# A change to a kernel

A Trainium2 kernel in raw Bass. Each change is traced through the code before it is run; then its result is given, and at the end why.

## The inputs

From the reference program:

~~~python
kernel_name = 'mk_prb_d2_jaxref_r4_139f95'
~~~

The reference program's inputs, by name, type and shape:

~~~text
L0_attn_x: float32 [4, 1024, 256]
L0_attn_W_qkv: float32 [256, 768]
L0_attn_b_qkv: float32 [768]
L0_attn_W_out: float32 [256, 256]
L0_attn_b_out: float32 [256]
L0_ffn_Wq: float32 [256, 256]
L0_ffn_routers: float32 [255, 256]
L0_ffn_leaf_keys: float32 [256, 256]
L0_ffn_leaf_values: float32 [256, 256]
L0_ffn_Wout_w: float32 [256, 256]
L0_ffn_Wout_b: float32 [256]
L1_attn_W_kqv: float32 [256, 768]
L1_attn_b_kqv: float32 [768]
L1_attn_W_o: float32 [256, 256]
L1_attn_b_o: float32 [256]
L1_ffn_router_w: float32 [256, 8]
L1_ffn_gate_w: float32 [8, 256, 256]
L1_ffn_up_w: float32 [8, 256, 256]
L1_ffn_down_w: float32 [8, 256, 256]
L1_ffn_shared_gate_w: float32 [256, 512]
L1_ffn_shared_up_w: float32 [256, 512]
L1_ffn_shared_down_w: float32 [512, 256]
~~~

## The kernel

This version passes the check below. Parts that the changes do not touch are left out, as marked.

~~~python
from contextlib import ExitStack
import concourse.bass as bass
from concourse import mybir
F32 = mybir.dt.float32
BF16 = mybir.dt.bfloat16
F32R = mybir.dt.float32r
ACT = mybir.ActivationFunctionType
ALU = mybir.AluOpType
AX = mybir.AxisListType
P = 128
B, T, D = 4, 1024, 256
N = B * T
NT = N // P
TB = T // P
KD = D // P
H, DK = 16, 16
NODE = 255
DEPTH = 8
E, ES = 8, 2
EA = E + ES
FF = 256
C = 512
NC_ = T // C
EPS = 1e-5
SCALE = 1.0 / DK ** 0.5
NEG = -1.0e30
LOWEST = -3.0e38
HP = 7
G4 = 4
NG = H // G4
PAIRS = [(0, 0), (0, 1), (1, 0), (1, 1), (0, 2), (2, 0)]
ROWS = len(PAIRS) * DK
ROWS_M = ROWS + 3
class Steps:
    def __init__(self, eng, sem):
        self.eng, self.sem, self.at, self.n, self.outer = eng, sem, 0, 0, []
    def did(self, instruction):
        instruction.then_inc(self.sem, 1)
        self.n += 1
        self.eng.wait_ge(self.sem, self.at + self.n)
    def enter(self, i, per):
        self.outer.append((self.at, self.n))
        self.at, self.n = self.at + self.n + i * per, 0
    def leave(self, count, per):
        assert self.n == per, (self.n, per)
        self.at, self.n = self.outer.pop()
        self.n += count * per
def spread(main, other):
    merged, k = [], 0
    for i, item in enumerate(main):
        merged.append(item)
        upto = len(other) * (i + 1) // len(main)
        merged += other[k:upto]
        k = upto
    return merged
steps = [(qc, kt) for qc in range(NC_) for kt in range(4 * (qc + 1))]
units = [(hh, i, part) for hh in range(G4) for i in range(TB) for part in range(1 + (i >= 4))]
NS_, NU = len(steps), len(units)
AT = NU // 8
KQ_ORDER = [0, 2, 1, 3]
NV = NC_ * EA
NQ = 2 * NV
def outputs(first, end):
    return [(e, 0, j - lag) for j in range(first, end + 1) for e, lag in (("O1", 0), ("O3", 1), ("O2", 0), ("O4", 1))
            if first <= j - lag < end]
def attention_order():
    order = [("A", 0, u) for u in range(NU)] + [("N", 0, 0), ("NT", 0, 0), ("R", 0, 0)]
    early = outputs(0, TB // 2)
    pending = None
    for g in range(NG):
        order += [("S0", g, 0), ("S1", g, 0)]
        for t in range(NS_):
            found = []
            if g + 1 < NG:
                found = [("A", g + 1, u) for u in range(AT * t, min(NU, AT * t + AT))]
                if AT * t < NU <= AT * t + AT:
                    found.append(("N", g + 1, 0))
            more = t + 1 < NS_
            order += found[0:2] + [("S0", g, t + 1)] * more + found[2:3] + [("S1", g, t + 1)] * more
            order += found[3:4] + [("PV", g, t)] + found[4:]
            if pending:
                order.append(pending)
                pending = None
            if AT * (t - 1) < NU <= AT * t and g + 1 < NG:
                order.append(("NT", g + 1, 0))
            if g + 1 == NG and t >= 5:
                order += early[:3]
                del early[:3]
            if t + 1 == NS_ or steps[t + 1][0] != steps[t][0]:
                order.append(("CE", g, steps[t][0]))
                pending = ("CT", g, steps[t][0])
            if g == 0 and t == 0:
                order.append(("STATS", 0, 0))
            if g == 0 and t == 2:
                order.append(("RT", 0, 0))
    return order + early + [pending] + outputs(TB // 2, TB)
def tile_order():
    order = [(e, 0) for e in ("T0", "T1", "T1L", "T2", "T3")]
    for j in range(TB):
        back, more = j > 0, j + 1 < TB
        for e in ("H0", "K0", "H1", "K0L", "H2", "K1", "T0", "K1A", "H3", "T1", "H4", "H5", "T1L", "H6",
                  "T2", "H7", "H8", "T3", "H9", "H10"):
            if e[0] == "H":
                order.append((e, j))
            elif e[0] == "K" and back:
                order.append((e, j - 1))
            elif e[0] == "T" and more:
                order.append((e, j + 1))
    return order + [(e, TB - 1) for e in ("K0", "K0L", "K1", "K1A")]
def expert_order():
    order = []
    for q in range(NQ + 2):
        for e, lag in (("G", 0), ("X", 1), ("U", 0), ("D", 2), ("M", 0)):
            if 0 <= q - lag < NQ:
                order.append((e, q - lag))
    return order
ATTENTION, TILES, EXPERTS = attention_order(), tile_order(), expert_order()
BOTH = spread(EXPERTS, TILES)
USES = [e for e in TILES if e[0] in ("T1", "T2", "T3", "K0", "K1")]
TILE_USE = {e: n for n, e in enumerate(USES)}
LAST_READ = {"T1": "xlow_ready", "T2": "half_ready", "T3": "tanh_done", "K0": "clow_ready", "K1": "x2_done"}
OWN = [(HP, HP + (H - HP + 1) // 2), (HP + (H - HP + 1) // 2, H)]
SHARE = [(0, 3), (3, 5), (5, HP)]
def output_banks(u):
    if u <= TB // 2:
        return 0, 1, u
    return (0, 3)[u % 2], (1, 4)[u % 2], u - 1
def q_span(qc, kt):
    first = max(qc * C, kt * P)
    return first, (qc + 1) * C - first
def build(nc, x, w_qkv, b_qkv, w_out, b_out0, wq, routersT, leafT, woutT, wout_b, w_kqv, b_kqv, b_kq, w_o,
          b_o, router_w, w_gate, w_up, w_down, out):
    ctx = ExitStack()
    with ctx:
        def sb(name, shape, dt=F32):
            return ctx.enter_context(nc.sbuf_tensor(name, shape, dt))
        xs = sb("xs", [P, NT, D])
        wqkv_r = sb("wqkv_r", [P, 2, KD, 3 * D], F32R)
        rq_r = sb("rq_r", [P, 2, KD, D], F32R)
        wout_r = sb("wout_r", [P, 2, KD, D], F32R)
        lw_r = sb("lw_r", [P, 2, KD, D], F32R)
        wkqv_r = sb("wkqv_r", [P, 2, KD, 3 * D], F32R)
        wo_r = sb("wo_r", [P, 2, KD, D], F32R)
        rw_r = sb("rw_r", [P, 2, KD, E], F32R)
        rw_s = sb("rw_s", [P, KD, E])
        bias_r = sb("bias_r", [2, 6 * D], F32R)
        BQKV, BOUT, BV, BO = 0, 3 * D, 4 * D, 5 * D
        ones_r = sb("ones_r", [2, P], F32R)
        bkq = sb("bkq", [P, 4])
        ident = sb("ident", [P, P])
        identb = sb("identb", [P, P], BF16)
        mask_n = sb("mask_n", [P, P], BF16)
        mask_t = sb("mask_t", [P, P], BF16)
        one = sb("one", [P, 1])
        pause = sb("pause", [P, 1])
        idle = sb("idle", [P, 3])
        half = sb("half", [P, TB])
        st = sb("st", [P, 2 * TB, 6])
        mv = sb("mv", [P, 2 * TB, 2])
        var = sb("var", [P, 2 * TB])
        rstd = sb("rstd", [P, 2 * TB])
        xbT = sb("xbT", [P, 2, KD, T], F32R)
        nmp = sb("nmp", [P, G4, TB, 2])
        nm = sb("nm", [P, TB, G4])
        nmr = sb("nmr", [P, TB, G4])
        nmb = sb("nmb", [P, TB, G4], BF16)
        ns = sb("ns", [P, TB, 3, G4])
        rc = sb("rc", [P, G4, G4])
        LG = sb("LG", [P, TB, E])
        LP = sb("LP", [P, TB, E])
        CMB = sb("CMB", [P, TB, E])
        lmax = sb("lmax", [P, TB])
        lsum = sb("lsum", [P, TB])
        top8 = sb("top8", [P, TB, 8])
        rep8 = sb("rep8", [P, TB, 8])
        xn2 = [sb(f"xn2_{i}", [P, D]) for i in range(2)]
        AREA = 26944
        base = nc.sbuf_base
        arena = sb("arena", [P, AREA])
        free, pieces = [0], []
        def take(shape, dt=F32, rows=P):
            words = 1
            for n in shape:
                words *= n
            if dt == BF16:
                words //= 2
            pieces.append(nc.alloc_sbuf_tensor_at(f"piece{len(pieces)}", [rows, *shape], dt, offset=base + 4 * free[0]))
            free[0] += (words + 7) // 8 * 8
            assert free[0] <= AREA, free[0]
            return pieces[-1][(slice(None),) * (1 + len(shape))]
        parts = take([4, 3, T], BF16)
        QS = [take([G4, T], BF16) for _ in range(2)]
        KS = [take([G4, T], BF16) for _ in range(2)]
        rest_at, free[0] = free[0], 0
        QS.append(take([G4, T], BF16))
        KS.append(take([G4, T], BF16))
        assert free[0] <= 4 * 3 * T // 2
        free[0] = 4 * 3 * T // 2 + G4 * T // 2
        cT = [take([2, KD, P], F32R) for _ in range(2)]
        free[0] = rest_at
        pt_at = free[0]
        PT = [take([G4, C]) for _ in range(2)]
        vaug = take([TB, H, 32])
        ctxN = take([TB, D])
        CA = take([C])
        NR = take([T], BF16, rows=3 * G4)
        cT8 = take([T], rows=E)
        free[0] = pt_at
        XF = [take([C]) for _ in range(2)]
        RR = take([C])
# ... lines 211 to 214 left out
        SG = [take([C]) for _ in range(2)]
        HS = [take([C]) for _ in range(2)]
        HF = [take([C]) for _ in range(2)]
        h_at = free[0]
        HR = [take([2, C], F32R) for _ in range(4)]
        tiles_at = free[0]
        free[0] = h_at
        YT = take([KD, NC_, C])
# ... lines 223 to 247 left out
        PS = ctx.enter_context(nc.psum_tensor("PS", [P, 8, C], F32))
        ACC, TILE = 3, 7
        scr_parts = nc.dram_tensor("scr_parts", (4, P, 3, T), BF16).ap()
        scr_ones = nc.dram_tensor("scr_ones", (3 * G4, T), BF16).ap()
        scr_cmb = nc.dram_tensor("scr_cmb", (EA, T), F32).ap()
        scr_w = nc.dram_tensor("scr_w", (EA, P, 2, KD, 3 * FF), F32).ap()
        s = {name: ctx.enter_context(nc.semaphore(name)) for name in (
# ... lines 255 to 260 left out
            "aug_ready ln_ready lnT_done bhigh_ready blow2_ready kq_done kq_evac parts_ready "
            "parts_stored v_done v_evac lshifted lprobs_ready cmb_ready cmbT_done cmbT_ready "
            "cmb_stored stack0 stack1 stack2 neg0 neg1 neg2 a_scored a_maxed ns_ready nsT_done nr_ready "
            "s_scored p_ready pv_done c_evac ctxT_done cn_done woT_done wohigh_ready wolow_ready "
            "wo_done wo_added "
# ... lines 266 to 271 left out
        def W(eng, name, b, per, c):
            if c > 0:
                eng.wait_ge(s[name] if isinstance(name, str) else name, b * per + c)
        block = ctx.enter_context(nc.Block())
        @block.sync
        def _(sp):
# ... lines 278 to 305 left out
            def attention(b):
                def store_parts(n):
                    W(sp, "parts_ready", b, 8, 4 * n + 4)
                    for blk in KQ_ORDER[2 * n:2 * n + 2]:
                        sp.dma_start(scr_parts[blk], parts[:, blk, :, :]).then_inc(s["parts_stored"], 16)
                def load_stack(g):
                    if g % 2 == 0:
                        W(sp, "parts_stored", b, 64, 32 * (g // 2) + 32)
                    W(sp, "pv_done", b, NG * NS_, NS_ * (g - 2))
                    p0 = (g % 2) * G4 * DK
                    for dst, base, side in ((KS, 0, 1), (QS, 2, 0)):
                        for r, pair in enumerate(PAIRS):
                            src = scr_parts[base + g // 2, p0:p0 + G4 * DK, pair[side], :]
                            sp.dma_start(dst[g % 3][r * DK:(r + 1) * DK, :, :],
                                         src.rearrange("(h d) t -> d h t", d=DK)).then_inc(stack[g % 3], 16)
                    if g < 3:
                        sp.dma_start(KS[g][ROWS:ROWS_M, :, :], scr_ones.rearrange("(p h) t -> p h t", h=G4)).then_inc(stack[g], 16)
                def load_neg(g):
                    W(sp, "nr_ready", b, 2 * NG, 2 * g + 2)
                    for p in range(3):
                        sp.dma_start(QS[g % 3][ROWS + p:ROWS + p + 1, :, :], NR[p * G4:(p + 1) * G4, :]).then_inc(neg[g % 3], 16)
                store_parts(0)
                load_stack(0)
# ... lines 329 to 338 left out
            def load_cb(e, slot):
                src = scr_cmb[bass.ds(e, 1), :].partition_broadcast(P).rearrange("p o t -> p (o t)")
                sp.dma_start(cb[slot], src).then_inc(ec[slot], 16)
            def experts(b):
                W(sp, "pv_done", b, NG * NS_, NG * NS_)
                W(sp, "cmb_stored", b, 16, 16)
                for e in range(2):
                    load_cb(e, e)
                for e in range(2, EA):
                    W(sp, "hf_ready", b, NQ, 4 * (e - 1))
                    load_cb(e, e % 2)
                W(sp, "y_added", b, TB, TB)
                ov = out.rearrange("(b n p) d -> b p n d", p=P, b=B)
                sp.dma_start(ov[bass.ds(b, 1), :, :, :].rearrange("o p n d -> p (o n) d"),
                             xs[:, bass.ds(b * TB, TB), :]).then_inc(s["stored"], 16)
# ... lines 354 to 362 left out
        def _(pool):
            G = nc.gpsimd
# ... lines 365 to 372 left out
            step.did(G.memset(half[:, :], -0.5))
            step.did(G.memset(mask_n[:, :], 0.0))
            step.did(G.memset(mask_t[:, :], 0.0))
            step.did(G.affine_select(out=mask_n[:, :], in_=mask_n[:, :], compare_op=ALU.is_ge, fill=NEG,
                                     base=0, pattern=[[-1, P]], channel_multiplier=1))
            step.did(G.affine_select(out=mask_t[:, :], in_=mask_t[:, :], compare_op=ALU.is_ge, fill=NEG,
                                     base=0, pattern=[[1, P]], channel_multiplier=-1))
            G.tensor_scalar(identb[:, :], ident[:, :], 1.0, None, ALU.mult).then_inc(s["const_done"], 1)
            def power(n, sl):
                pool.wait_ge(s["var_ready"], n)
                lo = sl * TB
                G.tensor_tensor(rstd[:, lo:lo + TB], var[:, lo:lo + TB], half[:, :], ALU.pow).then_inc(s["rstd_ready"], 1)
            def tile(kind, j, bt):
                if kind[0] != "H":
                    return
                h, sl, g = int(kind[1:]), j % 2, gates[j % 2]
                q, k, v = (qkv[sl][:, :, i, :] for i in range(3))
                if h < len(SHARE):
                    a, z = SHARE[h]
                    if h == 0:
                        W(pool, "qkv_ready", bt, TB, j + 1)
                        W(pool, "part_reduced", bt, 2 * TB, 2 * j)
                    i = G.tensor_tensor(prod[:, a:z, :, :], q[:, a:z, :].unsqueeze(2).to_broadcast([P, z - a, H, DK]),
                                        k.unsqueeze(1).to_broadcast([P, z - a, H, DK]), ALU.mult)
                    if h == len(SHARE) - 1:
                        i.then_inc(s["mulp_done"], 1)
                levels = {3: range(0, 5), 4: range(5, 6), 5: range(6, 7), 9: range(7, 8)}.get(h, ())
                for l in levels:
# ... lines 401 to 406 left out
                    if l == DEPTH - 1:
                        W(pool, "backT_done", bt, TB, j - 1)
                    to = leaf[sl] if l == DEPTH - 1 else tree[l].rearrange("p (n c) -> p n c", c=2)
                    step.did(G.tensor_tensor(to[:, :, 1], tree[l - 1], g[:, m - 1:2 * m - 1], ALU.mult))
                    i = G.tensor_tensor(to[:, :, 0], tree[l - 1], to[:, :, 1], ALU.subtract)
                    if l < DEPTH - 1:
                        step.did(i)
                    else:
                        i.then_inc(s["leaf_ready"], 1)
                if 6 <= h < 6 + len(SHARE):
                    a, z = SHARE[h - 6]
                    if h == 6:
                        W(pool, "probs_ready", bt, TB, j + 1)
                        W(pool, "part_reduced", bt, 2 * TB, 2 * j + 1)
                    i = G.tensor_tensor(prod[:, a:z, :, :], prob[:, a:z, :].unsqueeze(2).to_broadcast([P, z - a, DK, H]),
                                        v.rearrange("p g d -> p d g").unsqueeze(1).to_broadcast([P, z - a, DK, H]), ALU.mult)
                    if h - 6 == len(SHARE) - 1:
                        i.then_inc(s["mulp_done"], 1)
            def expert(kind, q, b):
                if kind != "M":
                    return
                v = q // 2
                e, c = divmod(v, 2)
                if q % 4 == 2 and 2 <= e + 1 < EA:
                    W(pool, "y_done", b, NQ, 4 * e)
                    rest(2)
                    load_weights(e + 1)
                if v % 2 == 0 and q % 2 == 0:
                    W(pool, ec[e % 2], b, 16 * 5, 16 * (e // 2 + 1))
                W(pool, "hs_ready", b, NQ, q + 1)
                W(pool, "hlow_ready", b, NQ, q - 1)
                G.tensor_tensor(HF[q % 2], HS[q % 2], cb[e % 2][:, c * C:(c + 1) * C], ALU.mult).then_inc(s["hf_ready"], 1)
            def rest(i):
                G.tensor_tensor(idle[:, i:i + 1], one[:, :], one[:, :], ALU.mult)
            def load_weights(e):
                G.dma_start(ww[e % 2], scr_w[e]).then_inc(ew[e % 2], 16)
            def both(b, events):
                for kind, n in events:
                    if kind[0] in "THK":
                        tile(kind, n, b + 1)
                    else:
                        expert(kind, n, b)
            def start(b):
                W(pool, "ln_ready", b, TB, 1)
                rest(0)
                G.memset(vaug[:, :, :, DK:32], 1.0).then_inc(s["aug_ready"], 1)
                W(pool, "pv_done", b, NG * NS_, 3 * NS_)
                rest(1)
                for e in range(2):
                    load_weights(e)
# ... lines 457 to 475 left out
        def _(dve):
            V = nc.vector
            step = Steps(dve, s["d_step"])
            def low(to, whole, high):
                return V.tensor_tensor(to, whole, high.bitcast(F32), ALU.subtract)
            def norm_stats(tile0, sl, first=0):
                lo = sl * TB
                V.memset(pause[:, :], 0.0)
                for j in range(first, TB):
                    i = V.bn_stats(st[:, lo + j, :], xs[:, tile0 + j, :])
                step.did(i)
                V.memset(pause[:, :], 0.0)
                for j in range(TB):
                    i = V.bn_aggr(mv[:, lo + j, :], st[:, lo + j, :])
                step.did(i)
                V.tensor_scalar(var[:, lo:lo + TB], mv[:, lo:lo + TB, 1], EPS, None, ALU.add).then_inc(s["var_ready"], 1)
            V.memset(nmp[:, :, :, :], LOWEST)
            V.memset(rep8[:, :, :], -1.0)
            dve.wait_ge(s["x_loaded"], 16)
# ... lines 495 to 505 left out
            def tile(kind, j, bt):
                sl = j % 2
                q, k, v = (qkv[sl][:, :, i, :] for i in range(3))
                def scores(a, z):
                    return V.tensor_tensor(prod[:, a:z, :, :], q[:, a:z, :].unsqueeze(2).to_broadcast([P, z - a, H, DK]),
                                           k.unsqueeze(1).to_broadcast([P, z - a, H, DK]), ALU.mult)
                def values(a, z):
                    return V.tensor_tensor(prod[:, a:z, :, :], prob[:, a:z, :].unsqueeze(2).to_broadcast([P, z - a, DK, H]),
                                           v.rearrange("p g d -> p d g").unsqueeze(1).to_broadcast([P, z - a, DK, H]), ALU.mult)
                def summed(a, z):
                    return V.tensor_reduce(att[:, a:z, :], prod[:, a:z, :, :], AX.X, ALU.add)
                if kind == "T0":
                    W(dve, "xT_done", bt, TB, j - 1)
# ... lines 519 to 533 left out
                elif kind in ("H4", "H10"):
                    n = 2 * j + 1 + (kind == "H10")
                    W(dve, "mulp_done", bt, 2 * TB, n)
                    summed(0, HP).then_inc(s["part_reduced"], 1)
                    W(dve, "part_reduced", bt, 2 * TB, n)
                    if kind == "H10":
                        W(dve, "backT_done", bt, TB, j - 1)
                        V.tensor_tensor(ctx0[sl], att, mx.unsqueeze(2).to_broadcast([P, H, DK]), ALU.mult).then_inc(s["ctx_ready"], 1)
                elif kind == "H5":
                    step.did(V.tensor_reduce(mx, att, AX.X, ALU.max))
                    V.tensor_tensor(att, att, mx.unsqueeze(2).to_broadcast([P, H, H]), ALU.subtract).then_inc(s["shifted"], 1)
                elif kind == "H6":
                    W(dve, "probs_ready", bt, TB, j + 1)
                    step.did(V.tensor_reduce(sums, prob, AX.X, ALU.add))
                    V.reciprocal(mx, sums)
                    if j > 0:
                        V.bn_stats(st[:, TB + j - 1, :], xs[:, bt * TB + (j - 1), :])
                    step.did(values(*OWN[0]))
                elif kind == "H7":
                    step.did(values(*OWN[1]))
                elif kind == "H8":
                    summed(*OWN[0])
                elif kind == "H9":
                    summed(*OWN[1])
                elif kind == "K0L":
                    W(dve, "chigh_ready", bt, TB, j + 1)
                    i = low(clT[sl][:, 1, :, :], PS[:, TILE, :].rearrange("p (k t) -> p k t", k=4), clT[sl][:, 0, :, :])
                    i.then_inc(s["clow_ready"], 1)
                elif kind == "K1A":
                    W(dve, "out_done", bt, TB, j + 1)
                    V.tensor_tensor(xs[:, bt * TB + j, :], PS[:, TILE, 0:D], xs[:, bt * TB + j, :], ALU.add).then_inc(s["x2_done"], 1)
            def expert(kind, q, b):
                if kind == "M":
                    W(dve, "silu_done", b, NQ, q + 1)
                    W(dve, "gu_done", b, 2 * NQ, 2 * q + 2)
                    W(dve, "hf_ready", b, NQ, q - 1)
                    V.tensor_tensor(HS[q % 2], SG[q % 2], PS[:, (2 * q + 1) % 3, :], ALU.mult).then_inc(s["hs_ready"], 1)
                elif kind == "X":
                    W(dve, "hhigh_ready", b, NQ, q + 1)
                    low(HR[q % 4][:, 1, :], HF[q % 2], HR[q % 4][:, 0, :]).then_inc(s["hlow_ready"], 1)
            def both(b, events):
                for kind, n in events:
                    if kind[0] in "THK":
                        tile(kind, n, b + 1)
                    else:
                        expert(kind, n, b)
                for j in range(TB):
                    W(dve, "yT_done", b, TB, j + 1)
                    V.tensor_tensor(xs[:, b * TB + j, :], PS[:, j % 2, 0:D], xs[:, b * TB + j, :], ALU.add).then_inc(s["y_added"], 1)
            def attention(b, more):
                dve.wait_ge(s["x2_done"], b * TB + TB)
                norm_stats(b * TB, 1, TB - 1)
                dve.wait_ge(s["rstd_ready"], b * 2 + 2)
                for j in range(TB):
                    W(dve, "lnT_done", b, TB, j - 1)
                    V.tensor_scalar(xn2[j % 2][:, :], xs[:, b * TB + j, :], mv[:, TB + j, 0:1], rstd[:, TB + j:TB + j + 1],
                                    ALU.subtract, ALU.mult).then_inc(s["ln_ready"], 1)
                    if j >= 1:
                        low_xb(b, j - 1)
                low_xb(b, TB - 1)
                for u in range(8):
                    blk, c = KQ_ORDER[u // 2], u % 2
                    to = [parts[:, blk, p, c * C:(c + 1) * C] for p in range(3)]
                    W(dve, "kq_evac", b, 8, u + 1)
                    step.did(V.tensor_copy(to[0], XF[u % 2]))
                    step.did(V.tensor_tensor(RR, XF[u % 2], to[0], ALU.subtract))
                    step.did(V.tensor_copy(to[1], RR))
                    V.tensor_tensor(to[2], RR, to[1], ALU.subtract).then_inc(s["parts_ready"], 1)
                    if u < 7:
                        W(dve, "parts_ready", b, 8, u + 1)
                for kind, g, u in ATTENTION:
                    if kind == "A":
                        hh, i, part = units[u]
                        w = min(C, (i + 1) * P - part * C)
                        W(dve, "a_scored", b, NG * NU, g * NU + u + 1)
                        V.tensor_reduce(nmp[:, hh, i, part:part + 1], PS[:, u % 2, 0:w], AX.X, ALU.max).then_inc(s["a_maxed"], 1)
                    elif kind == "N":
                        W(dve, "a_maxed", b, NG * NU, (g + 1) * NU)
                        W(dve, "nsT_done", b, 2 * NG, 2 * g)
                        step.did(V.tensor_reduce(nm[:, :, :].rearrange("p i h -> p h i"), nmp[:, :, :, :], AX.X, ALU.max))
                        step.did(V.tensor_scalar(nm[:, :, :], nm[:, :, :], -1.0, None, ALU.mult))
                        step.did(V.tensor_copy(nmb[:, :, :], nm[:, :, :]))
                        V.tensor_copy(ns[:, :, 0, :], nmb[:, :, :])
                        step.did(V.tensor_tensor(nmr[:, :, :], nm[:, :, :], nmb[:, :, :], ALU.subtract))
                        step.did(V.tensor_copy(nmb[:, :, :], nmr[:, :, :]))
                        V.tensor_copy(ns[:, :, 1, :], nmb[:, :, :])
                        V.tensor_tensor(ns[:, :, 2, :], nmr[:, :, :], nmb[:, :, :], ALU.subtract).then_inc(s["ns_ready"], 1)
                    elif kind == "STATS":
                        if more:
                            norm_stats((b + 1) * TB, 0)
                    elif kind == "R":
                        W(dve, "v_evac", b, TB, TB)
                        step.did(V.tensor_reduce(lmax[:, :], LG[:, :, :], AX.X, ALU.max))
                        V.tensor_tensor(LP[:, :, :], LG[:, :, :], lmax[:, :].unsqueeze(2).to_broadcast([P, TB, E]),
                                        ALU.subtract).then_inc(s["lshifted"], 1)
                        W(dve, "lprobs_ready", b, 1, 1)
                        step.did(V.tensor_reduce(lsum[:, :], LP[:, :, :], AX.X, ALU.add))
                        step.did(V.reciprocal(lmax[:, :], lsum[:, :]))
                        step.did(V.tensor_tensor(LP[:, :, :], LP[:, :, :], lmax[:, :].unsqueeze(2).to_broadcast([P, TB, E]), ALU.mult))
                        V.memset(pause[:, :], 0.0)
                        for j in range(TB):
                            i = V.max(top8[:, j, :], LP[:, j, :])
                        step.did(i)
                        step.did(V.tensor_copy(rep8[:, :, 0:2], top8[:, :, 0:2]))
                        V.memset(pause[:, :], 0.0)
                        for j in range(TB):
                            i = V.match_replace(out=CMB[:, j, :], in_to_replace=rep8[:, j, :], in_values=LP[:, j, :], imm_value=0.0)
                        step.did(i)
                        V.tensor_tensor(CMB[:, :, :], LP[:, :, :], CMB[:, :, :], ALU.subtract).then_inc(s["cmb_ready"], 1)
                    elif kind == "CT":
                        k = 2 * g + u
                        W(dve, "ctxT_done", b, 2 * NG, k + 1)
                        got = PS[:, 2, :].rearrange("p (q h e) -> p q h e", q=4, h=G4)
                        step.did(V.reciprocal(rc[:, :, :], got[:, :, :, DK]))
                        V.tensor_tensor(ctxN[:, 4 * u:4 * u + 4, g * G4 * DK:(g + 1) * G4 * DK].rearrange("p q (h d) -> p q h d", d=DK),
                                        got[:, :, :, 0:DK], rc[:, :, :].unsqueeze(3).to_broadcast([P, 4, G4, DK]),
                                        ALU.mult).then_inc(s["cn_done"], 1)
                    elif kind == "O2":
                        W(dve, "wohigh_ready", b, TB, u + 1)
                        low(cT[u % 2][:, 1, :, :], PS[:, output_banks(u)[0], 0:D].rearrange("p (k t) -> p k t", k=KD),
                            cT[u % 2][:, 0, :, :]).then_inc(s["wolow_ready"], 1)
                    elif kind == "O4":
                        W(dve, "wo_done", b, TB, u + 1)
                        V.tensor_tensor(xs[:, b * TB + u, :], PS[:, output_banks(u)[1], 0:D], xs[:, b * TB + u, :], ALU.add).then_inc(s["wo_added"], 1)
            def low_xb(b, j):
                W(dve, "bhigh_ready", b, TB, j + 1)
                t = slice(j * P, (j + 1) * P)
                low(xbT[:, 1, :, t], PS[:, 4 + j % 2, 0:D].rearrange("p (k t) -> p k t", k=KD), xbT[:, 0, :, t]).then_inc(s["blow2_ready"], 1)
            dve.wait_ge(s["rstd_ready"], 1)
            marks = [i for i, e in enumerate(TILES) if e[0] in ("H1", "H8")][:EA]
            for i, (kind, j) in enumerate(TILES):
                tile(kind, j, 0)
                if i in marks:
                    e = marks.index(i)
                    dve.wait_ge(s["ehigh_done"], e + 1)
                    low(ehl[e % 2][:, 1, :, :], eraw[e % 2], ehl[e % 2][:, 0, :, :]).then_inc(s["elow_done"], 1)
            dve.wait_ge(s["others_loaded"], 16 * (B - 1))
            for slot in range(2):
                dve.wait_ge(e_stored[slot], 16 * (EA // 2))
            per = 4 + 8 * 3 + NG * 5 + 7 + 2 * NG + 6 * TB
            with dve.Fori(0, B - 1) as b:
                step.enter(b, per)
                attention(b, True)
                dve.wait_ge(s["rstd_ready"], b * 2 + 3)
                both(b, BOTH)
                step.leave(B - 1, per)
            attention(B - 1, False)
            both(B - 1, EXPERTS)
        @block.scalar
        def _(act):
            A = nc.scalar
# ... lines 685 to 712 left out
            def expert(kind, q, b):
                if kind == "G":
                    W(act, "gu_done", b, 2 * NQ, 2 * q + 1)
                    W(act, "hs_ready", b, NQ, q - 1)
                    A.activation(SG[q % 2], PS[:, (2 * q) % 3, :], ACT.Silu).then_inc(s["silu_done"], 1)
                elif kind == "X":
                    W(act, "hf_ready", b, NQ, q + 1)
                    W(act, "y_done", b, NQ, q - 3)
                    A.copy(HR[q % 4][:, 0, :], HF[q % 2]).then_inc(s["hhigh_ready"], 1)
            def both(b, events):
                for kind, n in events:
                    if kind[0] in "THK":
                        tile(kind, n, b + 1)
                    else:
                        expert(kind, n, b)
                W(act, "y_done", b, NQ, NQ)
                A.copy(YT[:, 0, :, :], PS[:, ACC:ACC + 2, :])
                A.copy(YT[:, 1, :, :], PS[:, ACC + 2:ACC + 4, :]).then_inc(s["y_evac"], 1)
            def attention(b):
# ... lines 732 to 739 left out
                for j in range(TB):
# ... lines 741 to 743 left out
                    A.copy(vaug[:, j, :, 0:DK], PS[:, 4 + j % 2, 0:D].rearrange("p (h d) -> p h d", d=DK))
                    A.copy(LG[:, j, :], PS[:, 4 + j % 2, D:D + E]).then_inc(s["v_evac"], 1)
                for kind, g, u in ATTENTION:
                    if kind == "NT":
                        for c in range(2):
                            W(act, "nsT_done", b, 2 * NG, 2 * g + c + 1)
                            if c == 0 and g > 0:
                                W(act, neg[g - 1], b, 48 * (1 + (g == 1)), 48)
                            A.copy(NR[:, c * C:(c + 1) * C], PS[0:3 * G4, 2, :]).then_inc(s["nr_ready"], 1)
# ... lines 753 to 766 left out
                    elif kind == "CE":
                        k = 2 * g + u
                        W(act, "pv_done", b, NG * NS_, g * NS_ + (4 if u == 0 else NS_))
                        W(act, "ctxT_done", b, 2 * NG, k)
                        A.copy(CA, PS[:, 7, :]).then_inc(s["c_evac"], 1)
# ... lines 772 to 800 left out
        def _(pe):
            M = nc.tensor
            def three(to, left, right, start, stop=True, blocks=range(KD)):
                passes = [(k, a, z) for k in blocks for a, z in ((0, 0), (0, 1), (1, 0))]
                for n, (k, a, z) in enumerate(passes):
                    last = M.matmul(to, left(a, k), right(z, k), start=start and n == 0, stop=stop and n + 1 == len(passes))
                return last
            def bias(to, at, n):
                M.matmul(to, ones_r[:, :], bias_r[:, at:at + n], start=True, stop=False)
            pe.wait_ge(s["folds_loaded"], 64)
            for bank, left, right in ((0, wq_s, rT_s), (2, lT_s, wwT_s)):
                for m in range(KD):
                    for k in range(KD):
                        last = M.matmul(PS[:, bank + m, 0:D], left[:, k, m * P:(m + 1) * P], right[:, k, :], start=k == 0, stop=k == KD - 1)
            last.then_inc(s["fold_done"], 1)
            pe.wait_ge(s["const_done"], 1)
            pe.wait_ge(s["consts_ready"], 1)
# ... lines 818 to 820 left out
            def tile(kind, j, bt):
# ... lines 822 to 827 left out
                if kind == "T1":
                    W(pe, "xn_ready", bt, TB, j + 1)
                    for k in range(KD):
                        last = M.transpose(PS[:, TILE, k * P:(k + 1) * P], xn[sl][:, k * P:(k + 1) * P], ident[:, :])
                    last.then_inc(s["xT_done"], 1)
                elif kind in ("T2", "T3"):
                    left = lambda a, k: xnT[sl][:, a, k, :]
                    if kind == "T2":
                        W(pe, "xlow_ready", bt, TB, j + 1)
                        bias(PS[:, TILE, :], BQKV, C)
                        three(PS[:, TILE, :], left, lambda z, k: wqkv_r[:, z, k, 0:C], False).then_inc(s["proj1_done"], 1)
                    else:
                        bias(PS[:, TILE, 0:D], BQKV + C, D)
                        three(PS[:, TILE, 0:D], left, lambda z, k: wqkv_r[:, z, k, C:3 * D], False)
                        three(PS[:, TILE, D:2 * D], left, lambda z, k: rq_r[:, z, k, :], True).then_inc(s["proj2_done"], 1)
                elif kind == "K0":
                    W(pe, "leaf_ready", bt, TB, j + 1)
                    W(pe, "ctx_ready", bt, TB, j + 1)
                    c, lf = ctx0[sl].rearrange("p h d -> p (h d)"), leaf[sl].rearrange("p n c -> p (n c)")
                    for k in range(4):
                        a = (c, lf)[k // 2]
                        last = M.transpose(PS[:, TILE, k * P:(k + 1) * P], a[:, k % 2 * P:(k % 2 + 1) * P], ident[:, :])
                    last.then_inc(s["backT_done"], 1)
                elif kind == "K1":
                    W(pe, "clow_ready", bt, TB, j + 1)
                    to = PS[:, TILE, 0:D]
                    bias(to, BOUT, D)
                    three(to, lambda a, k: clT[sl][:, a, k, :], lambda z, k: wout_r[:, z, k, :], False, stop=False)
                    three(to, lambda a, k: clT[sl][:, a, 2 + k, :], lambda z, k: lw_r[:, z, k, :], False).then_inc(s["out_done"], 1)
            def expert(kind, q, b):
                v, f = divmod(q, 2)
                e, c = divmod(v, 2)
                if kind in ("G", "U"):
                    n = 2 * q + (kind == "U")
                    if kind == "G" and q == 4 * e:
                        W(pe, ew[e % 2], b, 16 * 5, 16 * (e // 2 + 1))
                    if n >= 3:
                        W(pe, "hs_ready" if (n - 3) % 2 else "silu_done", b, NQ, (n - 3) // 2 + 1)
                    o = (n % 2) * FF + f * P
                    three(PS[:, n % 3, :], lambda a, k: ww[e % 2][:, a, k, o:o + P], lambda z, k: xbT[:, z, k, c * C:(c + 1) * C],
                          True).then_inc(s["gu_done"], 1)
                elif kind == "D":
                    W(pe, "hlow_ready", b, NQ, q + 1)
                    for m in range(KD):
                        last = three(PS[:, ACC + 2 * m + c, :], lambda a, k: ww[e % 2][:, a, k, 2 * FF + m * P:2 * FF + (m + 1) * P],
                                     lambda z, k: HR[q % 4][:, z, :], e == 0 and f == 0, stop=e == EA - 1 and f == 1, blocks=[f])
                    last.then_inc(s["y_done"], 1)
            def both(b, events):
                for kind, n in events:
                    if kind[0] in "THK":
                        tile(kind, n, b + 1)
                    else:
                        expert(kind, n, b)
                W(pe, "y_evac", b, 1, 1)
                for j in range(TB):
                    W(pe, "y_added", b, TB, j - 1)
                    for m in range(KD):
                        last = M.transpose(PS[:, j % 2, m * P:(m + 1) * P], YT[:, m, j // 4, (j % 4) * P:(j % 4 + 1) * P], ident[:, :])
                    last.then_inc(s["yT_done"], 1)
            def attention(b):
                for j in range(TB):
                    W(pe, "ln_ready", b, TB, j + 1)
                    W(pe, "blow2_ready", b, TB, j - 1)
                    for k in range(KD):
                        last = M.transpose(PS[:, 4 + j % 2, k * P:(k + 1) * P], xn2[j % 2][:, k * P:(k + 1) * P], ident[:, :])
                    last.then_inc(s["lnT_done"], 1)
                for u in range(8):
                    m, c = KQ_ORDER[u // 2], u % 2
                    if u == 0:
                        W(pe, "blow2_ready", b, TB, TB)
                    W(pe, "kq_evac", b, 8, u - 3)
                    three(PS[:, u % 4, :], lambda a, k: wkqv_r[:, a, k, m * P:(m + 1) * P], lambda z, k: xbT[:, z, k, c * C:(c + 1) * C],
                          True).then_inc(s["kq_done"], 1)
                for j in range(TB):
                    W(pe, "v_evac", b, TB, j - 1)
                    left = lambda a, k: xbT[:, a, k, j * P:(j + 1) * P]
                    to = PS[:, 4 + j % 2, 0:D]
                    bias(to, BV, D)
                    three(to, left, lambda z, k: wkqv_r[:, z, k, 2 * D:3 * D], False)
                    three(PS[:, 4 + j % 2, D:D + E], left, lambda z, k: rw_r[:, z, k, :], True).then_inc(s["v_done"], 1)
                W(pe, "kq_evac", b, 8, 8)
                for kind, g, u in ATTENTION:
                    Q, K = QS[g % 3], KS[g % 3]
                    if kind == "A":
                        hh, i, part = units[u]
                        w = min(C, (i + 1) * P - part * C)
                        if u == 0:
                            n = 16 * 2 * len(PAIRS)
                            W(pe, stack[g % 3], b, n + 16 + n * (g % 3 == 0), n + 16 + n * (g == 3))
                        W(pe, "a_maxed", b, NG * NU, g * NU + u - 1)
                        diag = (i + 1) * P - part * C <= C
                        last = M.matmul(PS[:, u % 2, 0:w], Q[0:ROWS, hh, i * P:(i + 1) * P], K[0:ROWS, hh, part * C:part * C + w],
                                        start=True, stop=not diag)
                        if diag:
                            last = M.matmul(PS[:, u % 2, w - P:w], identb[:, :], mask_n[:, :], start=False, stop=True)
                        last.then_inc(s["a_scored"], 1)
                    elif kind == "NT":
                        W(pe, "ns_ready", b, NG, g + 1)
                        W(pe, "cn_done", b, 2 * NG, 2 * (g - 1) + 1)
                        for c in range(2):
                            if c == 1:
                                W(pe, "nr_ready", b, 2 * NG, 2 * g + 1)
                            for j in range(4):
                                last = M.transpose(PS[0:3 * G4, 2, j * P:(j + 1) * P], ns[:, 4 * c + j, :, :].rearrange("p a h -> p (a h)"), ident[:, :])
                            last.then_inc(s["nsT_done"], 1)
                    elif kind == "RT":
                        W(pe, "cmb_ready", b, 1, 1)
                        W(pe, "nr_ready", b, 2 * NG, 2)
                        for c in range(2):
                            W(pe, "cmbT_ready", b, 2, c)
                            for j in range(4):
                                last = M.transpose(PS[0:E, 2, j * P:(j + 1) * P], CMB[:, 4 * c + j, :], ident[:, :])
                            last.then_inc(s["cmbT_done"], 1)
                    elif kind in ("S0", "S1"):
                        qc, kt = steps[u]
                        q0, w = q_span(qc, kt)
                        p = int(kind[1])
                        if u == 0 and p == 0:
                            W(pe, neg[g % 3], b, 48 * (1 + (g % 3 == 0)), 48 * (g // 3 + 1))
                        W(pe, "p_ready", b, 2 * NG * NS_, 2 * (g * NS_ + u) + p - 1)
                        for hh in (2 * p, 2 * p + 1):
                            diag = q0 == kt * P
                            last = M.matmul(PS[:, 3 + hh, 0:w], K[0:ROWS_M, hh, kt * P:(kt + 1) * P], Q[0:ROWS_M, hh, q0:q0 + w],
                                            start=True, stop=not diag)
                            if diag:
                                last = M.matmul(PS[:, 3 + hh, 0:P], identb[:, :], mask_t[:, :], start=False, stop=True)
                        last.then_inc(s["s_scored"], 1)
                    elif kind == "PV":
                        qc, kt = steps[u]
                        q0, w = q_span(qc, kt)
                        W(pe, "p_ready", b, 2 * NG * NS_, 2 * (g * NS_ + u) + 2)
                        if kt == 0:
                            W(pe, "c_evac", b, 2 * NG, 2 * g + qc)
                            if g == 0:
                                W(pe, "v_evac", b, TB, TB)
                        for hh in range(G4):
                            last = M.matmul(PS[32 * hh:32 * hh + 32, 7, q0 - qc * C:q0 - qc * C + w], vaug[:, kt, g * G4 + hh, :],
                                            PT[u % 2][:, hh, 0:w], start=kt == 0, stop=kt == 4 * qc + 3)
                        last.then_inc(s["pv_done"], 1)
                    elif kind == "CT":
                        k = 2 * g + u
                        W(pe, "c_evac", b, 2 * NG, k + 1)
                        W(pe, "cn_done", b, 2 * NG, k)
                        W(pe, "nr_ready", b, 2 * NG, 2 * min(NG, g + 1 + u))
                        W(pe, "cmbT_ready", b, 2, 2)
                        for j in range(4):
                            last = M.transpose(PS[:, 2, j * P:(j + 1) * P], CA[:, j * P:(j + 1) * P], ident[:, :])
                        last.then_inc(s["ctxT_done"], 1)
                    elif kind == "O1":
                        W(pe, "cn_done", b, 2 * NG, 2 * (NG - 1) + 1 + u // 4)
                        W(pe, "wolow_ready", b, TB, output_banks(u)[2])
                        for k in range(KD):
                            last = M.transpose(PS[:, output_banks(u)[0], k * P:(k + 1) * P], ctxN[:, u, k * P:(k + 1) * P], ident[:, :])
                        last.then_inc(s["woT_done"], 1)
                    elif kind == "O3":
                        W(pe, "wolow_ready", b, TB, u + 1)
                        W(pe, "wo_added", b, TB, output_banks(u)[2])
                        to = PS[:, output_banks(u)[1], 0:D]
                        bias(to, BO, D)
                        three(to, lambda a, k: cT[u % 2][:, a, k, :], lambda z, k: wo_r[:, z, k, :], False).then_inc(s["wo_done"], 1)
                W(pe, "wo_added", b, TB, TB)
            for kind, j in TILES:
                tile(kind, j, 0)
            with pe.Fori(0, B - 1) as b:
                attention(b)
                both(b, BOTH)
            attention(B - 1)
            both(B - 1, EXPERTS)
def kernel(**inputs):
    import numpy as np
# ... lines 998 to 1013 left out
    }
    nc = bacc.Bacc("TRN2", target_bir_lowering=False, num_devices=1)
    laid = {k: np.ascontiguousarray(v) for k, v in laid.items()}
    aps = [nc.dram_tensor(f"in_{k}", v.shape, mybir.dt.from_np(v.dtype), kind="ExternalInput").ap() for k, v in laid.items()]
    out = nc.dram_tensor("out_0", (N, D), F32, kind="ExternalOutput").ap()
    build(nc, *aps, out)
    r = run_bass_kernel_spmd(nc, [{f"in_{k}": v for k, v in laid.items()}], core_ids=[0])
    return r.results[0]["out_0"].reshape(B, T, D)
~~~

## The check

Each version is built for the chip and then run in the instruction-level simulator with its race detector on. The run must end, and the outputs must be finite and agree with the reference within bounds. A version can fail by a data race, a semaphore race, a deadlock, NaN or inf, wrong values, a read of memory that it has not written, or a refusal by the build. The simulator fills memory that was never written with NaN and refuses most reads of bytes that still belong to an earlier tile. The race detector takes semaphore waits and drains, with what follows from them, as order. Queue order serves between TensorE's matmuls and transposes, except in the row-tile case below; on another engine it does not order a compute instruction's write after an earlier compute instruction's read, whatever the distance. It also counts as data races, when nothing orders them, two engines on one PSUM bank and 32-partition quadrant, reads included; two matmuls from different row tiles of one tiling mode into one bank and quadrant; and two Pool instructions in which different Q7 cores both read or both write the same 16 partitions, the cores being counted from each operand's start partition. A wait on an engine's compute instruction covers its earlier compute instructions. Most reads of SBUF or PSUM bytes last written under another tensor's name are refused, padding included.

## Change 1, to the kernel above

~~~diff
--- before.py
+++ after.py
@@ -121,6 +121,8 @@
 LAST_READ = {"T1": "xlow_ready", "T2": "half_ready", "T3": "tanh_done", "K0": "clow_ready", "K1": "x2_done"}
 OWN = [(HP, HP + (H - HP + 1) // 2), (HP + (H - HP + 1) // 2, H)]
 SHARE = [(0, 3), (3, 5), (5, HP)]
+def a_banks(g):
+    return (0, 1, 3, 4, 5, 6) if g == 0 else (0, 1)
 def output_banks(u):
     if u <= TB // 2:
         return 0, 1, u
@@ -606,7 +608,7 @@
                         hh, i, part = units[u]
                         w = min(C, (i + 1) * P - part * C)
                         W(dve, "a_scored", b, NG * NU, g * NU + u + 1)
-                        V.tensor_reduce(nmp[:, hh, i, part:part + 1], PS[:, u % 2, 0:w], AX.X, ALU.max).then_inc(s["a_maxed"], 1)
+                        V.tensor_reduce(nmp[:, hh, i, part:part + 1], PS[:, a_banks(g)[u % len(a_banks(g))], 0:w], AX.X, ALU.max).then_inc(s["a_maxed"], 1)
                     elif kind == "N":
                         W(dve, "a_maxed", b, NG * NU, (g + 1) * NU)
                         W(dve, "nsT_done", b, 2 * NG, 2 * g)
@@ -914,12 +916,14 @@
                         if u == 0:
                             n = 16 * 2 * len(PAIRS)
                             W(pe, stack[g % 3], b, n + 16 + n * (g % 3 == 0), n + 16 + n * (g == 3))
-                        W(pe, "a_maxed", b, NG * NU, g * NU + u - 1)
+                        ring = a_banks(g)
+                        W(pe, "a_maxed", b, NG * NU, g * NU + u - (len(ring) - 1))
+                        bank = ring[u % len(ring)]
                         diag = (i + 1) * P - part * C <= C
-                        last = M.matmul(PS[:, u % 2, 0:w], Q[0:ROWS, hh, i * P:(i + 1) * P], K[0:ROWS, hh, part * C:part * C + w],
+                        last = M.matmul(PS[:, bank, 0:w], Q[0:ROWS, hh, i * P:(i + 1) * P], K[0:ROWS, hh, part * C:part * C + w],
                                         start=True, stop=not diag)
                         if diag:
-                            last = M.matmul(PS[:, u % 2, w - P:w], identb[:, :], mask_n[:, :], start=False, stop=True)
+                            last = M.matmul(PS[:, bank, w - P:w], identb[:, :], mask_n[:, :], start=False, stop=True)
                         last.then_inc(s["a_scored"], 1)
                     elif kind == "NT":
                         W(pe, "ns_ready", b, NG, g + 1)
~~~

### Trace

1. Hunks in order.
 - Hunk 1 adds `a_banks(g)`: PSUM banks (0,1,3,4,5,6) for g=0, (0,1) otherwise.
 - Hunk 2: the VectorE max of kind "A" reads `PS[:, a_banks(g)[u % len], 0:w]` and increments a_maxed as before.
 - Hunk 3: the TensorE "A" wait becomes `g * NU + u - (len(ring) - 1)`, and both matmuls, the mask one included, write `PS[:, bank, ...]`. No SBUF buffer, shape or semaphore is added.

2. Do writer and reader pick the same bank? Both index by u modulo 6 for g=0 and modulo 2 otherwise. NU = 4·(8+4) = 48. Trips: u=0 bank 0, u=3 bank 4, u=4 bank 5, u=6 bank 0, u=47 (47%6=5) bank 6. The mask matmul uses the same `bank` and columns w-P:w, inside 512. They agree.

3. Reuse inside g=0: u=6 waits a_maxed ≥ b·NG·NU+1, so the max of u=0, the earlier user of bank 0, is done. u=47 waits for 42, that is units 0..41; bank 6 was last used by u=41. The ring distance is right, and a_scored orders each read after its write.

4. Handover to g=1: u=0 waits 48-1 = 47, and bank 0 was last read by unit 42. u=1 waits 48, and bank 1 was last read by unit 43. Closed by `g * NU + u - (len(ring) - 1)` with len 2.

5. Do the scores S0/S1 of g=0, in banks 3..6, overwrite maxima still being read? The first S0 waits on neg[0]. Its DMA follows nr_ready 2, which follows nsT_done, which follows ns_ready, raised after VectorE's `W(dve, "a_maxed", b, NG * NU, (g + 1) * NU)`, i.e. all 48. Closed by that chain.

6. Who held banks 0,1,3..6 before u=0..5, whose a_maxed count is at most 0 within the batch, so that W emits at most the g·NU base? For g=0, u≤5 gives c = u-5 ≤ 0, and W emits no wait at all. Banks 0..3 held the key and query projections (`PS[:, u % 4, :]`); `W(pe, "kq_evac", b, 8, 8)` closes banks 0, 1 and 3. Bank 6 last held the previous batch's expert sums; the wait on y_evac before the YT transposes closes it.

7. Banks 4 and 5 are different. The value projection writes `PS[:, 4 + j % 2, 0:D]` and router columns D:D+E; ScalarE reads them with `A.copy(vaug[:, j, :, 0:DK], PS[:, 4 + j % 2, 0:D]...)` and `A.copy(LG[:, j, :], PS[:, 4 + j % 2, D:D + E]).then_inc(s["v_evac"], 1)`. TensorE's last such wait is at j=7: `W(pe, "v_evac", b, TB, j - 1)` = 6, covering reads j=0..5. Reads j=6 (bank 4) and j=7 (bank 5) remain open. Does anything before u=3 and u=4 cover them?

8. Candidates. kq_evac 8: the evacuation on ScalarE is partly left out, but no unprinted line stands between the last v_evac copy and the ATTENTION loop, so no kq_evac increment in this stretch can come after j=7's copies. Stack wait at u=0: stack[0] follows `load_stack(0)`, which waits on parts_stored, from parts_ready 4, from VectorE after kq_evac; its pv_done count is negative and gives no wait. None of these follows the last v_evac. VectorE's `W(dve, "v_evac", b, TB, TB)` is in "R", after all A units and N. TensorE's own `W(pe, "v_evac", b, TB, TB)` is at PV of g=0, later still. The NT of ScalarE, which formerly gave S0 its order through nr_ready, also comes after A.

9. Consequence: A u=4 starts a matmul into bank 5, all four quadrants, while ScalarE may still be reading j=7 from it; at u=3 nothing that is printed orders the write to bank 4 after the read of j=6. The Trainium skill's PSUM page says a TensorE write and a ScalarE read on one bank and quadrant at the same time collide, and its overview page that engines are independent unless a semaphore orders them. Program order on TensorE cannot order ScalarE's read. The DMA round trip for the stacks may make the overlap rare in time, but it is no order over v_evac.

10. Other possible faults: the waits were only loosened in count, each met by earlier VectorE maxima, so no deadlock appears; operands remain fp32 PSUM within one bank. The first fault is the unordered pair on banks 4/5 in the first batch, in the absence of a v_evac wait before A. It does not depend on values or slot space. Forecast: a data race, reported as a PSUM conflict between TensorE and ScalarE.

Verdict before the run: it fails with a data race (chance of passing: 4 in 100).

### Result

The version failed with a data race.

~~~text
PsumBankConflict: PSUM bank conflict (core 0): PE WRITE(PS) and the earlier Activation READ(PS) both use PSUM bank 4, partitions 0-31, and nothing orders them: the earlier instruction is Activation instruction #104 and engine PE is only synchronized with Activation instructions through #102.
Prior Instruction I-5611 : ACT TensorCopy out=[dt.float32@LG_set+48:[[64, 128], [1, 8]]] in=[dt.float32@PS_set+2304:[[4096, 128], [1, 8]]]  update:S[v_evac]++1
Current Instruction I-8038 :  PE Matmult out=[dt.float32@PS_set+2048:[[4096, 128], [1, 512]]] in=[dt.bfloat16@piece3_52_set:[[4096, 96], [1, 512]], dt.bfloat16@piece1_50_set+384:[[4096, 96], [1, 128]]] start_tensor_calc=True stop_tensor_calc=False tile_size=(128, 128) tile_position=(0, 0) 
~~~

## Trying a fix

Steps 7 and 9 found this: Activation #104 is `LG` copy j=6 (`LG_set+48`, PS 2304 = bank 4, column D); PE's write at 2048 is unit u=3. PE knows only #102, j=5. A full v_evac wait before the loop covers bank 5 too.

~~~diff
--- before.py
+++ after.py
@@ -909,4 +909,5 @@
                     three(PS[:, 4 + j % 2, D:D + E], left, lambda z, k: rw_r[:, z, k, :], True).then_inc(s["v_done"], 1)
                 W(pe, "kq_evac", b, 8, 8)
+                W(pe, "v_evac", b, TB, TB)
                 for kind, g, u in ATTENTION:
                     Q, K = QS[g % 3], KS[g % 3]
~~~

The wait for all TB v_evac increments puts both open ScalarE reads, j=6 on bank 4 and j=7 on bank 5, before any A matmul. The copies need only v_done from TensorE, which raises it earlier, so no deadlock follows. Later S0/S1 writes to banks 3 to 6 still follow all 48 maxima through neg[0]. The remaining risk is an earlier user of bank 6 in the setup lines left out, which seems small. Chance of passing: 93 in 100.

The patched version passed the check.

The run confirms that the wait for all eight v_evac increments suffices in the simulator; the patched version was not run on a chip. It cures the fault and keeps the six-bank ring, but units 0 to 2, on banks 0, 1 and 3, now also wait for the last copies; waits at units 3 and 4 instead, which were not run, would spare them. "The copies need only v_done" rests on left-out lines; the pass shows no deadlock.

## Why change 1 failed

Two engines on one PSUM bank and quadrant need an order that the second one has waited for, whatever the addresses; the rule comes from the message and the Trainium skill's PSUM page, which gives a hardware error and wrong reads for a real overlap. A chip is therefore exposed, though whether the DMA delay separates the accesses in time is not run.

Before the change the "A" units stayed on banks 0 and 1. The first scores in banks 3 to 6 waited on neg, whose load follows ScalarE's nr_ready copies, issued after the v_evac copies.

The trace in hindsight. The forecast was right. Step 7 decided it by counting the last v_evac wait before "A" on TensorE; step 8 then ruled out the other orders. The ring waits of step 3 and the handover of step 4, recounted, hold. The result settles the doubt over bank 4 and j=6. The bank 5 pair of step 9 was not reported, as the message stops at unit 3, but the patched version orders it too. Step 8 used a partly left-out stretch; the printed end of the ScalarE loop carries its point for j=7. That the overlap "may" be rare in time is a guess, not run.

To carry over. When a change moves a use into PSUM banks that an earlier phase used on another engine, count the last wait of the new user's engine on that phase: a double-buffer wait of `j - 1` leaves the last two uses open unless a later wait covers them, directly or through another engine.
